# A change to a kernel

A Trainium2 kernel in raw Bass. Each change is traced through the code before it is run; then its result is given, and at the end why.

## The inputs

The reference program's inputs, by name, type and shape:

~~~text
x: float32 [2, 256, 128]
ctx_1024: float32 [2, 512, 128]
L0_attn_W1: float32 [128, 384]
L0_attn_b1: float32 [384]
L0_attn_Wp: float32 [128, 128]
L0_attn_bp: float32 [128]
L0_xattn_g1: float32 [128]
L0_xattn_b1: float32 [128]
L0_xattn_g2: float32 [128]
L0_xattn_b2: float32 [128]
L0_xattn_Wq: float32 [128, 1024]
L0_xattn_Wkv: float32 [128, 2048]
L0_xattn_Wout: float32 [1024, 128]
L0_ffn_ln1_w: float32 [128]
L0_ffn_ln2_w: float32 [128]
L0_ffn_Wq: float32 [128, 128]
L0_ffn_bq: float32 [128]
L0_ffn_Wk: float32 [128, 32]
L0_ffn_bk: float32 [32]
L0_ffn_Wv: float32 [128, 32]
L0_ffn_bv: float32 [32]
L0_ffn_qn_w: float32 [8]
L0_ffn_kn_w: float32 [8]
L0_ffn_Wg: float32 [8, 8]
L0_ffn_bg: float32 [8]
L0_ffn_Wo: float32 [128, 128]
L0_ffn_bo: float32 [128]
L0_ffn_Wr: float32 [128, 8]
L0_ffn_br: float32 [8]
L0_ffn_W1: float32 [8, 128, 512]
L0_ffn_b1: float32 [8, 512]
L0_ffn_W2: float32 [8, 256, 128]
L0_ffn_b2: float32 [8, 128]
~~~

## The kernel

This version passes the check below. Parts that the changes do not touch are left out, as marked.

~~~python
import concourse.bass as bass
from concourse import mybir
from contextlib import ExitStack
F = mybir.dt.float32
R = mybir.dt.float32r
ACT = mybir.ActivationFunctionType
ALU = mybir.AluOpType
X = mybir.AxisListType.X
P = 128
NEG = -2.0 ** 100
KB = 1024
B, S, D, SC = 2, 256, 128, 512
NT = B * S // P
# ... lines 14 to 18 left out
NE, HID = 8, 256
# ... lines 20 to 26 left out
def decoder_layer(nc, d_a, d_x, d_ctx, d_cols, d_wkv, d_wq, d_wout, d_g, d_we1, d_we2, d_be, d_out):
    ctx = ExitStack()
    with ctx:
        def sem(name):
            return ctx.enter_context(nc.semaphore(name))
# ... lines 32 to 36 left out
        xs = at("xs", NT * D, F, 2112)
# ... lines 38 to 81 left out
        ps = ctx.enter_context(nc.psum_tensor("ps", [P, 8, 512], F))
        def bank(n, a=0, b=512):
            return ps[:, n, a:b]
        idR = cR[:, 0:P]
        up = cR[:, P:2 * P]
        low = cR[:, 2 * P:3 * P]
        def attn_buffers(tag, o_qst, o_kst, o_vp, o_pt, o_ots, o_otok, o_ott, o_qs, o_ks, o_h, kgroups):
            a = Attn()
            a.s_qsplit, a.s_ksplit = sem(tag + "q_split"), sem(tag + "k_split")
# ... lines 91 to 97 stand in the diff
            a.qst = at(tag + "qst", 4 * 512, R, o_qst)
            a.kst = at(tag + "kst", 2048, R, o_kst)
            a.vh = 4 * kgroups
            a.vp = at(tag + "vpad", NT * a.vh * 32, F, o_vp)
            a.pt = [at(f"{tag}pt{i}", 2048, F, o_pt[i]) for i in range(3)]
            a.ots = at(tag + "ots", 1024, F, o_ots)
# ... lines 104 to 110 left out
        a1 = attn_buffers("sa_", LAT + 24 * KB, LAT + 32 * KB, LAT + 40 * KB,
                          [LAT, LAT + 8 * KB, LAT + 16 * KB], o_ot + 4 * KB,
                          o_q, o_q + 2 * KB, LAT, LAT + 8 * KB, LAT + 16 * KB, 4)
# ... lines 114 to 117 left out
        a2 = attn_buffers("ga_", f0, f0 + 8 * KB, e2 + 2 * KB, [f1, f1 + 8 * KB, f2],
                          f2 + 8 * KB, f2 + 12 * KB, f2 + 14 * KB, e1 + 8 * KB, e2, e1 + 5 * KB, 1)
# ... lines 120 to 124 left out
        w1r = at("w1_raw", NE * 512, F, o_kch)
        w1h = at("w1_hi", NE * 512, R, o_kcl)
        w1l = at("w1_lo", NE * 512, R, o_vc)
        w2r = at("w2_raw", NE * 256, F, o_klh)
        w2h = at("w2_hi", NE * 256, R, o_kll)
        w2l = at("w2_lo", NE * 256, R, o_vl)
# ... lines 131 to 133 left out
        xmh = [at("xm_hi0", NE * S, R, o_klh + 8 * KB), at("xm_hi1", NE * S, R, f1)]
        xml = [at("xm_lo0", NE * S, R, o_vl + 8 * KB), at("xm_lo1", NE * S, R, f1 + 8 * KB)]
# ... lines 136 to 141 left out
        lg = at("logits", 3 * NT * NE, F, sc + 6 * KB)
        mk = at("mask", NT * NE, F, sc + 6 * KB + 512)
# ... lines 144 to 153 left out
        s_ldA, s_ldx, s_ldc, s_ldv, s_ldk, s_ldq, s_ldo = (sem(n) for n in (
            "ld_self_attn", "ld_x", "ld_ctx", "ld_wv", "ld_wk", "ld_wq", "ld_wout"))
        s_ldg, s_ldb, s_ld1, s_ld2, s_store = (sem(n) for n in ("ld_ffn", "ld_be", "ld_w1", "ld_w2", "store"))
        s_c0, s_const, s_zero, s_constR = (sem(n) for n in ("const0", "const", "zeroed", "const_r_ready"))
        s_dv, s_ac, s_po = sem("dve_chain"), sem("act_chain"), sem("pool_chain")
        s_vhi, s_vlo, s_khi, s_klo = (sem(n) for n in ("wv_hi", "wv_lo", "wk_hi", "wk_lo"))
        s_cst, s_crs, s_cln, s_cT, s_cTh, s_cTl = (sem(n) for n in (
            "ctx_stats", "ctx_rstd", "ctx_ln", "ctx_T", "ctxT_hi_ready", "ctxT_ready"))
        s_qkv, s_h = sem("qkv"), sem("h")
        s_vch, s_vev, s_kch, s_kev, s_kdn = (sem(n) for n in (
            "v_chunk", "v_evacuated", "k_chunk", "k_hi_done", "k_done"))
        s_OtT, s_ott, s_pj, s_x1p = (sem(n) for n in ("o_T", "o_T_sb", "proj", "x_pre"))
        s_st, s_rs, s_xn = sem("ln_stats"), sem("ln_rstd"), sem("ln_done")
        s_lnT, s_lnTf, s_lnTs = sem("lat_T"), sem("lat_T_sb"), sem("lat_T_split")
        s_lch, s_lhi, s_llo = sem("lat_chunk"), sem("lat_hi"), sem("lat_done")
        s_S, s_mx, s_ex, s_tr, s_cpA, s_cpD, s_pv, s_oev = (sem(n) for n in (
            "x_scores", "x_max", "x_exp", "x_transposed", "x_copied_act", "x_copied_dve", "x_pv", "x_o_evacuated"))
        s_rc, s_rcT, s_rcS, s_R, s_on, s_xo, s_xadd = (sem(n) for n in (
            "x_recip", "x_recip_T", "x_recip_sb", "x_recip_bcast", "x_normed", "x_out", "x_added"))
        s_q1, s_q1h, s_q1l = sem("q_chunk"), sem("q_hi_done"), sem("q_done")
        s_w1h, s_w1l, s_w2h, s_w2l = (sem(n) for n in ("w1_hi_done", "w1_lo_done", "w2_hi_done", "w2_lo_done"))
        s_g = {n: sem("g_" + n) for n in (
            "x2T", "x2Tsb", "ss", "rstd", "qkv", "h", "sq", "rms", "OtT", "ott", "gl", "gpre", "e", "gated", "gT",
# ... lines 177 to 194 left out
        def _(sp):
# ... lines 196 to 206 left out
            sp.dma_start(wbe[0:NE, :], d_be).then_inc(s_ldb, 16)
            for b in range(B):
                sp.wait_ge(s_g["v"], 2 * b + 2)
                sp.dma_start(d_out[:, S * b:S * b + S], xs[:, S * b:S * b + S]).then_inc(s_store, 16)
            sp.wait_ge(s_store, 16 * B)
        @block.gpsimd
        def _(pool):
# ... lines 214 to 230 left out
            for e in range(NE):
# ... lines 232 to 241 left out
            pool.wait_ge(s_w1l, NE)
# ... lines 243 to 258 left out
        def q_transposes(pe, a, b, bk, s_done):
            for g in range(4):
                for i in range(2):
                    pe.transpose(ps[:, bk + g // 2, 256 * (g % 2) + P * i:256 * (g % 2) + P * i + P],
                                 a.qs[:, (2 * b + i) * 512 + P * g:(2 * b + i) * 512 + P * g + P],
                                 ident[:, :]).then_inc(s_done, 1)
        def pe_stacks(pe, a, b, bq, bk):
            kg = a.kg
            if b == 0:
                pe.wait_ge(s_zero, 2 if a is a1 else 5)
            pe.wait_ge(a.s_qsplit, b + 1)
            q_transposes(pe, a, b, bq, a.s_T)
            pe.wait_ge(a.s_ksplit, b + 1)
            for g in range(kg):
                for i in range(2):
# ... lines 274 to 283 stand in the diff
            return a.s_E, 2 * (r - 1) + hf + 1
        def pe_scores(pe, a, r):
            b, kind = ROUNDS[r]
            if r % 3 == 0:
                pe.wait_ge(a.s_q_ev, b + 1)
                pe.wait_ge(a.s_k_ev, b + 1)
            tok = 256 * b
            n = 4 if kind == 0 else 2
# ... lines 292 to 298 stand in the diff
                              up.unsqueeze(1).to_broadcast([P, n, P]), start=True, stop=False,
                              skip_group_check=True)
                for m in range(n):
                    g = m if kind == 0 else 2 * (kind - 1) + m
                    q0 = 512 * g + tok + (0 if kind == 0 else P)
                    k0 = 512 * g + tok
                    for j in quads:
                        s = slice(32 * j, 32 * j + 32)
                        last = pe.matmul(ps[:, j, w * m:w * m + w], a.qst[s, q0:q0 + P], a.kst[s, k0:k0 + w],
                                         start=False, stop=True, skip_group_check=True)
                last.then_inc(a.s_S, 1)
        def pe_maxrows(pe, a, b, bk):
            pe.wait_ge(a.s_nm, b + 1)
            q_transposes(pe, a, b, bk, a.s_q2T)
# ... lines 313 to 319 stand in the diff
            q1 = tok + (P if kind == 0 else 0)
            for hf in range(2):
                pe.wait_ge(*free_scoresT(a, r, hf))
                quads = (2 * hf, 2 * hf + 1)
                for j in quads:
                    pe.matmul(ps[:, j, :].rearrange("p (n w) -> p n w", n=n)[:, :, 0:P], idR,
                              low.unsqueeze(1).to_broadcast([P, n, P]), start=True, stop=False,
                              skip_group_check=True)
                for m in range(n):
# ... lines 329 to 331 left out
                    for j in quads:
                        s = slice(32 * j, 32 * j + 32)
                        last = pe.matmul(ps[:, j, w * m:w * m + w], a.kst[s, k0:k0 + P], a.qst[s, q0:q0 + w],
                                         start=False, stop=True, skip_group_check=True)
                last.then_inc(a.s_ST, 1)
        def pe_scores_shared(pe, a, r):
            b, kind = ROUNDS[r]
            if kind == 0:
                pe.wait_ge(a.s_q_ev, b + 1)
                pe.wait_ge(a.s_k_ev, 4 * b + 4)
            n = 4 if kind == 0 else 2
# ... lines 343 to 350 stand in the diff
                    q0 = 512 * g + 256 * b + (0 if kind == 0 else P)
                    j0 = 0 if kind == 0 else 2 * m
                    pe.matmul(ps[:, bk, :].rearrange("p (n w) -> p n w", n=n)[:, :, w - P:w], idR,
                              up.unsqueeze(1).to_broadcast([P, n, P]), start=True, stop=False,
                              skip_group_check=True)
                    last = pe.matmul(ps[:, bk, :].rearrange("p (n w) -> p n w", n=n), a.qst[:, q0:q0 + P],
                                     kk[:, j0:j0 + n, 0:w], start=False, stop=True, skip_group_check=True)
                last.then_inc(a.s_S, 1)
# ... lines 359 to 365 stand in the diff
            t0 = P if kind == 0 else 0
            qq = a.qst[:, :].rearrange("p (g t) -> p g t", g=4)
            for hf in range(2):
                pe.wait_ge(*free_scoresT(a, r, hf))
                for j in (2 * hf, 2 * hf + 1):
                    k0 = 1024 * b + 256 * j + t0
                    out = ps[:, j, :].rearrange("p (n w) -> p n w", n=n)
# ... lines 373 to 378 left out
        def pe_values(pe, a, b, half):
            pe.wait_ge(a.s_E, 2 * (3 * b + 2 + half))
            if half == 0:
                pe.wait_ge(a.s_vp, b + 1 if a is a2 else 1)
                if b > 0:
                    pe.wait_ge(a.s_O, 2 * b)
            short = a.pt[(3 * b) % 3]
            long = a.pt[(3 * b + 1 + half) % 3]
            for m in range(2):
                g = 2 * half + m
                for t, (buf, c0, w) in enumerate(((long, 256 * m, 256), (short, P * g, P))):
                    for j in range(4):
                        head = (4 * g + j) if a.kg > 1 else j
                        v0 = ((2 * b + t) * a.vh + head) * 32
                        last = pe.matmul(ps[32 * j:32 * j + 32, 4 + half, 256 * m + 256 - w:256 * m + 256],
                                         a.vp[:, v0:v0 + 32], buf[:, 512 * j + c0:512 * j + c0 + w],
# ... lines 395 to 401 stand in the diff
                    last = pe.transpose(ps[:, 4 + i, P * g:P * g + P], a.ots[:, c:c + P], ident[:, :])
                last.then_inc(a.s_OT, 1)
# ... lines 404 to 412 stand in the diff
                act.wait_ge(a.s_T, 16 + 4 * a.kg)
            if r == 3:
                act.wait_ge(a.s_PV, 2)
            for hf in range(2):
                act.wait_ge(a.s_ST, 2 * r + hf + 1)
                nc.scalar.activation(a.pt[r % 3][:, 1024 * hf:1024 * hf + 1024],
                                     ps[:, 2 * hf:2 * hf + 2, :].rearrange("p a b -> p (a b)"),
                                     ACT.Exp).then_inc(a.s_E, 1)
        def dve_max(dve, a, r, v, need):
# ... lines 422 to 424 left out
            for hf in range(2):
                dve.wait_ge(a.s_S, 2 * r + hf + 1)
                jj = slice(2 * hf, 2 * hf + 2)
                if a is a2:
                    src = ps[:, jj, :].rearrange("p j (g w) -> p (j g) w", g=4 if kind == 0 else 2)
                    g0 = 2 * hf if kind == 0 else 2 * (kind - 1) + hf
                    dst = st[:, 128 + 16 * t + 4 * g0:128 + 16 * t + 4 * g0 + (8 if kind == 0 else 4)]
                elif kind == 0:
                    src = ps[:, jj, :].rearrange("p j (g w) -> p j g w", g=4)
                    dst = nmf[:, t, :, jj].rearrange("p g j -> p j g")
                else:
                    src = ps[:, jj, :].rearrange("p j (g w) -> p j g w", g=2)
                    dst = nmf[:, t, 2 * (kind - 1):2 * kind, jj].rearrange("p g j -> p j g")
                dve.tensor_reduce(dst, src, X, ALU.max, negate=True).then_inc(a.s_max, 1)
            if kind == 2:
                dve.wait_ge(a.s_max, 2 * r + 2)
# ... lines 441 to 446 left out
        def dve_norm(dve, a, b, v, need):
            for i in range(2):
                t = 2 * b + i
                dve.wait_ge(a.s_OT, t + 1)
                src = ps[:, 4 + i, :].rearrange("p (h c) -> p h c", c=32)
                n = v(dve.reciprocal(st[:, 192 + 16 * t:208 + 16 * t], src[:, :, HD]))
                need(n)
                dve.tensor_tensor(a.otok[:, P * t:P * t + P].rearrange("p (h c) -> p h c", c=HD),
                                  src[:, :, 0:HD],
                                  st[:, 192 + 16 * t:208 + 16 * t].unsqueeze(2).to_broadcast([P, 16, HD]),
                                  ALU.mult).then_inc(a.s_O, 1)
        @block.tensor
        def _(pe):
# ... lines 460 to 478 left out
            pe_stacks(pe, a1, 0, 0, 2)
            pe_stacks(pe, a1, 1, 4, 6)
            pe.wait_ge(s_constR, 2)
            def v_chunk(n):
                t, half = n // 2, n % 2
                if n == 0:
                    pe.wait_ge(s_vlo, 1)
                    pe.wait_ge(a1.s_q_ev, 2)
                    pe.wait_ge(a1.s_k_ev, 2)
                if n >= 4:
                    pe.wait_ge(s_vev, n - 3)
                c = slice(1024 + 512 * half, 1536 + 512 * half)
# ... lines 491 to 498 left out
            pe.wait_ge(s_vev, 16)
            pe_maxrows(pe, a1, 0, 4)
            pe_maxrows(pe, a1, 1, 6)
            def k_chunk(n):
# ... lines 503 to 509 stand in the diff
                tt = slice(SC * b, SC * b + SC)
                three(bank(6 + n % 2), wkvh[:, cc], wkvl[:, cc], cTh[:, tt], cTl[:, tt]).then_inc(s_kch, 1)
            kn = 0
            def k_chunks(m):
# ... lines 514 to 537 left out
            for t in range(NT):
                pe.wait_ge(a1.s_O, t + 1)
# ... lines 540 to 553 left out
            for n, (kind, c) in enumerate(LCH):
# ... lines 555 to 563 left out
                elif kind == "k":
                    cc = slice(P * c, P * c + P)
                    three(bank(bk), wkvh[:, cc], wkvl[:, cc], lnTh[:, :], lnTl[:, :]).then_inc(s_lch, 1)
                else:
                    t, half = c // 2, c % 2
                    w = slice(1024 + 512 * half, 1536 + 512 * half)
# ... lines 570 to 572 left out
            def f_x2T(b, bk):
                pe.wait_ge(s_xn, 2 * NT + 2 * (b + 1))
                for i in range(2):
                    t = 2 * b + i
                    last = pe.transpose(bank(bk, P * i, P * i + P), xs[:, P * t:P * t + P], ident[:, :])
                last.then_inc(g["x2T"], 1)
            def f_qkv(b, bk):
                pe.wait_ge(g["x2Tsb"], b + 1)
# ... lines 581 to 626 left out
            def x_values(s):
# ... lines 628 to 635 left out
                for kt in range(KT):
                    for hh in range(2):
# ... lines 638 to 644 left out
                        last = pe.matmul(ps[64 * hh:64 * hh + 64, 7, 0:P], v, pT[:, p0:p0 + P],
                                         start=(kt == 0), stop=(kt == KT - 1))
                last.then_inc(s_pv, 1)
            def x_recip_rows(b, n, bk):
                pe.wait_ge(s_rc, 4 * b + n + 1)
                for i in range(2):
                    k = 32 * b + 16 * i + 4 * n
                    last = pe.transpose(ps[0:4, bk, P * i:P * i + P], rc[:, k:k + 4], ident[:, :])
                last.then_inc(s_rcT, 1)
            def x_recip_spread(b, n, bk):
                pe.wait_ge(s_rcS, 4 * b + n + 1)
                for m in range(2):
                    for hh in range(2):
                        last = pe.matmul(ps[64 * hh:64 * hh + 64, bk, 256 * m:256 * m + 256],
# ... lines 659 to 661 left out
            def x_slot(s):
# ... lines 663 to 675 left out
                elif what[0] == "rc":
                    x_recip_rows(what[1], what[2], 7)
                    bank7_read = (s_rcS, 4 * what[1] + what[2] + 1)
                elif what[0] == "R":
                    x_recip_spread(what[1], what[2], 7)
                    bank7_read = (s_on, 4 * what[1] + what[2] + 1)
                elif what[0] == "x2T":
                    f_x2T(0, 7)
                    bank7_read = (g["x2Tsb"], 1)
# ... lines 685 to 715 left out
            def f_mm(b, lhs, w, n, bk, s_done):
                for i in range(2):
                    t = 2 * b + i
                    last = pe.matmul(bank(bk, n * i, n * i + n), lhs[:, P * t:P * t + P], w,
                                     start=(i == 0), stop=True, skip_group_check=True)
# ... lines 721 to 728 stand in the diff
                pe.wait_ge(g["ott"], b + 1)
                if b == 0:
                    pe.wait_ge(g["h"], 4)
                else:
                    pe.wait_ge(g["lgr"], 1)
# ... lines 734 to 740 left out
            def f_h2T(b):
                pe.wait_ge(g["h2"], 2 * b + 2)
                f_T(b, h2, 6, g["h2T"])
            def f_logits(b):
                pe.wait_ge(g["h2Ts"], b + 1)
                f_mm(b, h2T, wG[:, G_WR:G_WR + NE], NE, 7, g["lg"])
            def f_mkT(b):
                pe.wait_ge(g["mk"], b + 1)
                for i in range(2):
                    t = 2 * b + i
                    last = pe.transpose(ps[0:NE, 6, P * i:P * i + P], mk[:, NE * t:NE * t + NE], ident[:, :])
                last.then_inc(g["mkT"], 1)
            def f_spread(b, j):
                bk = (2 if b == 0 else 6) + j % 2
                if j == 0:
                    pe.wait_ge(g["mkTs"], 2 * b + 2)
                    if b == 0:
                        pe.wait_ge(a2.s_E, 12)
# ... lines 759 to 762 left out
                for ee in range(2):
                    e = 2 * j + ee
                    last = pe.matmul(bank(bk, S * ee, S * ee + S), idR[0:NE, e:e + 1].to_broadcast([NE, P]),
                                     mkR[0:NE, S * b:S * b + S], start=(ee == 0), stop=True,
# ... lines 767 to 779 left out
            def bias_u(t):
                pe.wait_ge(g["be"], 2)
                tt = slice(P * t, P * t + P)
                pe.matmul(bank(t), mkR[0:NE, tt], beh[0:NE, :], start=False, stop=False)
                pe.matmul(bank(t), mkR[0:NE, tt], bel[0:NE, :], start=False, stop=True).then_inc(g["u"], 1)
            def f_b2(b):
                if b == 0:
                    pe.wait_ge(a2.s_O, 4)
                else:
                    pe.wait_ge(g["yr"], 2)
                f_mm(b, mkT[0:NE, :], wbe[0:NE, 512:640], P, 5, g["b2"])
            def act_T(t):
                pe.wait_ge(g["act"], t + 1)
                bk = (2 if t < 2 else 6) + t % 2
                if t >= 2:
                    pe.wait_ge(g["mb"], 8)
                for k in range(2):
# ... lines 797 to 803 stand in the diff
                if t == 1:
# ... lines 805 to 811 stand in the diff
                        w0 = slice(1024 * k + 512 * half, 1024 * k + 512 * half + 512)
                        for aa, ww in ((acTh, w2h), (acTh, w2l), (acTl, w2h)):
                            last = pe.matmul(bank(4 - 4 * (t % 2) + half), aa[:, a0], ww[:, w0],
                                             start=(n == 0), stop=(n == 5))
                            n += 1
                    last.then_inc(g["y"], 1)
            pe_stacks(pe, a2, 0, 4, 6)
# ... lines 819 to 821 left out
            pe.wait_ge(a2.s_k_ev, 4)
            f_x2T(1, 6)
            pe_scores_shared(pe, a2, 2)
            pe.wait_ge(s_xadd, 2)
            f_qkv(1, 7)
            pe_maxrows(pe, a2, 0, 4)
            pe_scoresT_shared(pe, a2, 0)
            pe_scoresT_shared(pe, a2, 1)
# ... lines 830 to 843 stand in the diff
            pe_scoresT_shared(pe, a2, 4)
            f_wo(0)
            pe_scoresT_shared(pe, a2, 5)
            f_h2T(0)
            pe_values(pe, a2, 1, 0)
            f_logits(0)
# ... lines 850 to 864 left out
            for t in range(2):
                for e in range(4, NE):
                    experts_u(e, t)
                bias_u(t)
            f_gT(1)
# ... lines 870 to 895 stand in the diff
        @block.scalar
        def _(act):
            A = nc.scalar
            n_ac = [0]
# ... lines 900 to 905 left out
            act.dma_start(xs[:, :], d_x).then_inc(s_ldx, 16)
# ... lines 907 to 918 left out
            A.activation(wkvh[:, 1024:2048], wkv[:, 1024:2048], ACT.Copy).then_inc(s_vhi, 1)
# ... lines 920 to 922 left out
            for b in range(B):
                act.wait_ge(s_h, 2 * b + 2)
                m = slice(32 * b, 32 * b + 32)
                A.activation(qs[:, m, 0, :].bitcast(R), hv[:, m, 0, :], ACT.Copy,
                             scale=HD ** -0.5).then_inc(s_kev, 1)
                A.activation(ks[:, m, 0, :].bitcast(R), hv[:, m, 1, :], ACT.Copy).then_inc(s_kev, 1)
# ... lines 929 to 933 left out
            A.activation(wkvh[:, 0:1024], wkv[:, 0:1024], ACT.Copy).then_inc(s_khi, 1)
            for b in range(B):
                act.wait_ge(a1.s_T, 16 * b + 8)
                A.activation(a1.qst[:, :].rearrange("p (g t) -> p g t", g=4)[:, :, 256 * b:256 * b + 256],
                             ps[:, 4 * b:4 * b + 2, :].rearrange("p a (g t) -> p (a g) t", g=2),
                             ACT.Copy).then_inc(a1.s_q_ev, 1)
            act.wait_ge(s_zero, 3)
            A.activation(a1.vp[:, :].rearrange("p (n c) -> p n c", c=32)[:, :, 0:HD], hv[:, :, 2, :],
                         ACT.Copy).then_inc(a1.s_vp, 1)
            for n in range(16):
                t, half = n // 2, n % 2
                act.wait_ge(s_vch, n + 1)
                A.activation(vc[:, 1024 * t + 512 * half:1024 * t + 512 * half + 512], bank(4 + n % 4),
                             ACT.Copy).then_inc(s_vev, 1)
# ... lines 948 to 950 left out
            def k_hi(m):
                nonlocal kn
                for _ in range(m):
                    c, b = kn // 2, kn % 2
                    act.wait_ge(s_kch, kn + 1)
                    A.activation(kch[:, (b * NP + c) * SC:(b * NP + c + 1) * SC], bank(6 + kn % 2),
                                 ACT.Copy).then_inc(s_khi, 1)
# ... lines 958 to 966 left out
            A.activation(a1.ott[:, :], bank(0), ACT.Copy).then_inc(s_ott, 1)
# ... lines 968 to 975 left out
            A.activation(lnTh[:, :], lnT[:, :], ACT.Copy).then_inc(s_lnTs, 1)
            for n, (kind, c) in enumerate(LCH):
                act.wait_ge(s_lch, n + 1)
                bk = n % 8
                if kind == "q":
                    if n == 0:
                        act.wait_ge(s_pj, 1)
                    A.activation(qh[:, S * c:S * c + S], bank(bk, 0, S), ACT.Copy, scale=XD ** -0.5).then_inc(s_lhi, 1)
                elif kind == "k":
                    A.activation(klh[:, :].rearrange("p (b c t) -> p b c t", b=B, c=NP)[:, :, c, :],
                                 bank(bk).rearrange("p (b t) -> p b t", b=B), ACT.Copy).then_inc(s_lhi, 1)
                else:
                    t, half = c // 2, c % 2
                    A.activation(vl[:, 1024 * t + 512 * half:1024 * t + 512 * half + 512], bank(bk),
                                 ACT.Copy).then_inc(s_lhi, 1)
            def x_exp(s):
                for u in range(2):
# ... lines 993 to 1000 left out
                    A.activation(pr[:, slot * 768:slot * 768 + 768],
                                 ps[:, 2 * u:2 * u + 2, :].rearrange("p a b -> p (a b)")[:, 0:768],
                                 ACT.Exp, bias=negmax[:, (2 * s + u) % 8:(2 * s + u) % 8 + 1],
                                 accum_out=psums[:, k:k + 1]).then_inc(s_ex, 1)
            def x_copy(s):
# ... lines 1006 to 1009 left out
                A.activation(pT[:, p0:p0 + 512], bank(5), ACT.Copy).then_inc(s_cpA, 1)
            def act_recip_rows(b, n, bk):
                act.wait_ge(s_rcT, 4 * b + n + 1)
                A.activation(recT[0:4, :], ps[0:4, bk, 0:256], ACT.Copy).then_inc(s_rcS, 1)
            def x_slot(s):
                what = SLOT.get(s, ("",))
                if what[0] == "q":
# ... lines 1017 to 1019 left out
                    A.activation(qh[:, S * c:S * c + S], bank(7, 0, S), ACT.Copy,
                                 scale=XD ** -0.5).then_inc(s_q1h, 1)
                elif what[0] == "x2T":
                    f_x2T(0, 7)
                elif what[0] == "rc":
# ... lines 1025 to 1034 left out
            def f_rms(b):
                act.wait_ge(s_xn, 2 * NT + 2 * b + 2)
                squares(b, xs, rq[:, 320 * b:320 * b + 256])
                rstd(st[:, 40 + 2 * b:42 + 2 * b], st[:, 36 + 2 * b:38 + 2 * b], 1.0 / D, e6).then_inc(g["rstd"], 1)
            def f_x2T(b, bk):
                act.wait_ge(g["x2T"], b + 1)
                act.wait_ge(s_w2l, 4)
                A.activation(x2T[:, S * b:S * b + S], bank(bk, 0, S), ACT.Copy,
                             scale=cols[:, C_L1:C_L1 + 1]).then_inc(g["x2Tsb"], 1)
# ... lines 1044 to 1050 left out
            def f_hi(b):
                act.wait_ge(g["ss"], b + 1)
                m = slice(2 * b, 2 * b + 2)
                A.activation(qs2[:, m, :, 0, :].bitcast(R), hq[:, m, 0:16, :], ACT.Copy,
                             scale=HD ** -0.5).then_inc(g["hi"], 1)
                A.activation(ks2[:, m, :, 0, :].bitcast(R), hq[:, m, 16:20, :], ACT.Copy).then_inc(g["hi"], 1)
                act.wait_ge(s_zero, 6)
# ... lines 1058 to 1067 stand in the diff
                return A.activation(dst[:, S * b:S * b + S], bank(bk, 0, S), ACT.Copy, **kw).then_inc(s_out, 1)
            def f_gate(b):
                act.wait_ge(g["gpre"], b + 1)
                A.activation(gat[:, S * b:S * b + S], gat[:, S * b:S * b + S], ACT.Exp,
                             scale=-1.0).then_inc(g["e"], 1)
# ... lines 1073 to 1077 left out
            def f_h2T(b):
                act.wait_ge(g["h2T"], b + 1)
                link(A.activation(h2T[:, S * b:S * b + S], bank(6, 0, S), ACT.Copy, scale=cols[:, C_L2:C_L2 + 1]))
                A.activation(h2h[:, S * b:S * b + S], h2T[:, S * b:S * b + S], ACT.Copy).then_inc(g["h2Ts"], 1)
            def f_mkT(b):
                act.wait_ge(g["mkT"], b + 1)
                A.activation(mkR[0:NE, S * b:S * b + S], ps[0:NE, 6, 0:S], ACT.Copy).then_inc(g["mkTs"], 1)
                A.activation(mkT[0:NE, S * b:S * b + S], ps[0:NE, 6, 0:S], ACT.Copy).then_inc(g["mkTs"], 1)
# ... lines 1086 to 1088 left out
            def act_hi(t):
                act.wait_ge(g["actT"], t + 1)
                A.activation(acTh[:, HID * t:HID * t + HID], bank((2 if t < 2 else 6) + t % 2, 0, 256),
                             ACT.Copy).then_inc(g["acTh"], 1)
            def mask_rows(b, j):
                act.wait_ge(g["bc"], 4 * b + j + 1)
                if 4 * b + j >= 2:
                    act.wait_ge(g["xm"], 4 * b + j - 1)
# ... lines 1097 to 1106 stand in the diff
                    last = A.activation(prod[:, k:k + P], bank(4 - 4 * (t % 2) + e // 4, P * (e % 4), P * (e % 4) + P),
                                        ACT.Copy, scale=mk[:, NE * t + e:NE * t + e + 1])
                    if e % 4 == 3:
                        last.then_inc(g["yr"], 1)
            for s in range(NS):
# ... lines 1112 to 1117 left out
                if s == 27:
                    act.wait_ge(s_w1l, NE)
                    f_rms(0)
                if s == 29:
                    f_head_rms(0)
                if s == 30:
# ... lines 1124 to 1130 stand in the diff
            act_maxrows(act, a2, 0, 4)
            act_exp(act, a2, 0)
            f_head_rms(1)
# ... lines 1134 to 1140 stand in the diff
            act_exp(act, a2, 3)
            f_copy(0, g["gT"], fT, 6, g["gTs"])
            act_exp(act, a2, 4)
            f_rms3(0)
            act_exp(act, a2, 5)
            f_h2T(0)
            act.wait_ge(s_ldb, 16)
            A.activation(beh[0:NE, :], wbe[0:NE, 0:512], ACT.Copy).then_inc(g["be"], 1)
            f_mkT(0)
            for j in range(3):
                mask_rows(0, j)
            f_copy(1, g["OtT"], a2.ott, 6, g["ott"])
            mask_rows(0, 3)
            f_gate(1)
# ... lines 1155 to 1178 stand in the diff
            V = nc.vector
            n_dv = [0]
            def v(ins):
                n_dv[0] += 1
                ins.then_inc(s_dv, 1)
# ... lines 1184 to 1250 left out
            def k_stack_ev(a, b, bk):
                kg = a.kg
                dve.wait_ge(a.s_T, (8 + 2 * kg) * (b + 1))
                if a is a2:
                    dve.wait_ge(s_zero, 7)
                    for j in range(4):
                        s = slice(32 * j, 32 * j + 32)
                        k0 = 1024 * b + 256 * j
                        V.tensor_copy(a.kst[s, k0:k0 + 256], ps[s, bk, 0:256]).then_inc(a.s_k_ev, 1)
                    return
                V.tensor_copy(a.kst[:, :].rearrange("p (g t) -> p g t", g=kg)[:, :, 256 * b:256 * b + 256],
                              ps[:, bk:bk + 2, :].rearrange("p a (g t) -> p (a g) t", g=2)).then_inc(a.s_k_ev, 1)
            k_stack_ev(a1, 0, 2)
            k_stack_ev(a1, 1, 6)
            dve.wait_ge(s_khi, 1)
            V.tensor_tensor(wkvl[:, 0:1024], wkv[:, 0:1024], wkvh[:, 0:1024].bitcast(F),
# ... lines 1267 to 1272 stand in the diff
                for _ in range(m):
                    c, b = kn // 2, kn % 2
                    dve.wait_ge(s_khi, kn + 2)
                    kk = slice((b * NP + c) * SC, (b * NP + c + 1) * SC)
# ... lines 1277 to 1293 stand in the diff
            def ln_stats(k, src, t0=0, t1=NT):
                dve.wait_ge(s_st, k) if k else dve.wait_ge(s_cst, 2)
                stats(src, range(t0, t1), s_st, mv)
            def ln_apply(k, src, dst, s_done, t0=0, t1=NT):
                dve.wait_ge(s_rs, k + 1)
                for t in range(t0, t1):
                    V.tensor_scalar(dst[:, P * t:P * t + P], src[:, P * t:P * t + P], mv[:, t, 0:1],
                                    st[:, 32 + t:33 + t], ALU.subtract, ALU.mult).then_inc(s_done, 1)
            def layernorm(k, src, dst, s_done):
                ln_stats(k, src)
                ln_apply(k, src, dst, s_done)
            dve.wait_ge(s_ldx, 16)
            n = v(V.tensor_tensor(xs[:, :].rearrange("p (t d) -> p t d", t=NT),
                                  xs[:, :].rearrange("p (t d) -> p t d", t=NT),
# ... lines 1308 to 1310 left out
            n = v(V.tensor_tensor(xs[:, :], bank(1), xs[:, :], ALU.add))
            need(n)
            layernorm(0, xs, xs, s_xn)
            dve.wait_ge(s_xn, NT)
            layernorm(1, xs, ln, s_xn)
# ... lines 1316 to 1330 left out
            def x_max(s):
                for u in range(2):
# ... lines 1333 to 1336 left out
                    V.tensor_reduce(negmax[:, k:k + 1],
                                    ps[:, 2 * u:2 * u + 2, :].rearrange("p a b -> p (a b)")[:, 0:768],
# ... lines 1339 to 1360 left out
            def x_add(b, bk):
                dve.wait_ge(s_xo, b + 1)
                V.tensor_tensor(xs[:, S * b:S * b + S], bank(bk, 0, S), xs[:, S * b:S * b + S],
                                ALU.add).then_inc(s_xadd, 1)
            def x_slot(s):
# ... lines 1366 to 1372 left out
                elif what[0] == "R":
                    x_norm(what[1], what[2], 7)
                elif what[0] == "qkv":
# ... lines 1376 to 1445 left out
            def f_gated(b):
# ... lines 1447 to 1453 left out
                return v(V.tensor_tensor(pair(x3, b), pair(xs, b), both(wG[:, G_BO:G_BO + P]), ALU.add))
# ... lines 1455 to 1459 left out
            def f_h2(b):
# ... lines 1461 to 1465 left out
                v(V.tensor_tensor(xs[:, w], xs[:, w], x3[:, w], ALU.add))
            def f_router(b):
                l3 = lg[:, 16 * b:16 * b + 16].rearrange("p (t e) -> p t e", t=2)
                l4 = lg[:, 32 + 16 * b:48 + 16 * b].rearrange("p (t e) -> p t e", t=2)
                top, pick = st[:, 88 + 2 * b:90 + 2 * b], st[:, 92 + 2 * b:94 + 2 * b]
                dve.wait_ge(g["lg"], b + 1)
                V.tensor_tensor(l3, bank(7, 0, 16).rearrange("p (t e) -> p t e", t=2),
                                wG[:, G_BR:G_BR + NE].unsqueeze(1).to_broadcast([P, 2, NE]), ALU.add
                                ).then_inc(g["lgr"], 1)
                dve.wait_ge(g["lgr"], b + 1)
                n = v(V.tensor_reduce(top, l3, X, ALU.max))
                need(n)
                n = v(V.tensor_tensor(l4, l3, top.unsqueeze(2).to_broadcast([P, 2, NE]), ALU.is_equal))
                need(n)
                n = v(V.tensor_tensor(l3, l4, wG[:, G_RK:G_RK + NE].unsqueeze(1).to_broadcast([P, 2, NE]), ALU.mult))
                need(n)
                n = v(V.tensor_reduce(pick, l3, X, ALU.max))
                need(n)
                V.tensor_tensor(mk[:, 16 * b:16 * b + 16].rearrange("p (t e) -> p t e", t=2), l3,
                                pick.unsqueeze(2).to_broadcast([P, 2, NE]), ALU.is_equal).then_inc(g["mk"], 1)
                w = slice(S * b, S * b + S)
                dve.wait_ge(g["h2Ts"], b + 1)
                V.tensor_tensor(h2l[:, w], h2T[:, w], h2h[:, w].bitcast(F), ALU.subtract).then_inc(g["low"], 1)
# ... lines 1489 to 1494 left out
            def gated_u(t):
                w = slice(HID * t, HID * t + HID)
                dve.wait_ge(g["eu"], t + 1)
                n = v(V.tensor_scalar(sg[:, w], sg[:, w], 1.0, None, ALU.add))
                need(n)
                n = v(V.reciprocal(sg[:, w], sg[:, w]))
                need(n)
                V.tensor_tensor(actf[:, w], bank(t, 0, 256), sg[:, w], ALU.mult).then_inc(g["act"], 1)
# ... lines 1503 to 1507 left out
            def f_b2(b):
                w = slice(S * b, S * b + S)
                dve.wait_ge(g["b2"], b + 1)
                V.tensor_tensor(xs[:, w], bank(5, 0, S), xs[:, w], ALU.add).then_inc(g["b2r"], 1)
            def choose(t):
                dve.wait_ge(g["yr"], 2 * t + 2)
                V.tensor_reduce(yv[:, P * t:P * t + P],
                                prod[:, 1024 * (t % 2):1024 * (t % 2) + 1024].rearrange("p (e d) -> p d e", e=NE),
# ... lines 1516 to 1518 left out
                return v(V.tensor_tensor(xs[:, P * t:P * t + P], xs[:, P * t:P * t + P], yv[:, P * t:P * t + P],
                                         ALU.add))
            n_rope = 0
            for s in range(NS):
# ... lines 1523 to 1532 left out
                if s == 19:
                    dve.wait_ge(s_xadd, 1)
                    ln_stats(2, xs, 0, 2)
                if s == 20:
                    ln_apply(2, xs, xs, s_xn, 0, 2)
# ... lines 1538 to 1550 left out
            k_stack_ev(a2, 0, 6)
            x_add(1, 7)
            dve.wait_ge(s_xadd, 2)
            ln_stats(3, xs, 2, 4)
            dve_max(dve, a2, 0, v, need)
# ... lines 1556 to 1578 stand in the diff
            for j in range(4):
                f_masked(0, j)
            f_gate_in(1)
            n = f_gated(1)
# ... lines 1583 to 1593 stand in the diff
            f_masked(1, 2)
            f_masked(1, 3)
            n = choose(1)
# ... lines 1597 to 1606 stand in the diff
            need(n)
            ln_stats(5, xs, 2, 4)
            ln_apply(5, xs, xs, g["v"], 2, 4)
def kernel(**inputs):
    import numpy as np
# ... lines 1612 to 1636 left out
    d_g = np.concatenate([
# ... lines 1638 to 1640 left out
        rows(np.arange(NE, 0, -1).astype(f32))], 1)
    col = np.stack([a["L0_xattn_g1"], a["L0_xattn_b1"], a["L0_xattn_g2"], a["L0_xattn_b2"], a["L0_ffn_ln1_w"],
                    a["L0_ffn_ln2_w"], np.full(P, 1e-5, f32), np.full(P, 1e-6, f32)], 1)
    arrays = {
# ... lines 1645 to 1647 left out
        "d_we2": a["L0_ffn_W2"].reshape(NE, 2, P, D).transpose(2, 1, 0, 3).reshape(P, -1),
# ... lines 1649 to 1658 left out
~~~

## The check

Each version is built for the chip and then run in the instruction-level simulator with its race detector on. The run must end, and the outputs must be finite and agree with the reference within bounds. A version can fail by a data race, a semaphore race, a deadlock, NaN or inf, wrong values, a read of memory that it has not written, or a refusal by the build. The simulator fills memory that was never written with NaN and refuses most reads of bytes that still belong to an earlier tile.

## Change 1, to the kernel above

~~~diff
--- before.py
+++ after.py
@@ -91,7 +91,8 @@
             a.s_T, a.s_q_ev, a.s_k_ev = sem(tag + "transposed"), sem(tag + "q_ready"), sem(tag + "k_ready")
             a.s_vp = sem(tag + "v_padded")
             a.s_S, a.s_max, a.s_nm = sem(tag + "scores"), sem(tag + "max_taken"), sem(tag + "negmax_split")
-            a.s_q2T, a.s_q2 = sem(tag + "q_with_max_T"), sem(tag + "q_with_max_ready")
+            a.s_q2T, a.s_q2a, a.s_q2d = (sem(tag + n) for n in (
+                "q_with_max_T", "q_with_max_ready_act", "q_with_max_ready_dve"))
             a.s_ST, a.s_E, a.s_PV = sem(tag + "scores_t"), sem(tag + "exp_done"), sem(tag + "pv_done")
             a.s_ots, a.s_OT, a.s_O = sem(tag + "o_copied"), sem(tag + "o_untransposed"), sem(tag + "o_normed")
             a.kg = kgroups
@@ -274,10 +275,6 @@
                     pe.transpose(ps[:, bk + g // 2, 256 * (g % 2) + P * i:256 * (g % 2) + P * i + P],
                                  a.ks[:, ((2 * b + i) * kg + g) * P:((2 * b + i) * kg + g + 1) * P],
                                  ident[:, :]).then_inc(a.s_T, 1)
-        def free_scores(a, r, hf):
-            if r == 3 and a is a2:
-                return a.s_E, 5 + hf
-            return (a.s_max, 2 * (r - 1) + hf + 1) if r else None
         def free_scoresT(a, r, hf):
             if r % 3 == 0 and (r == 0 or a is a2):
                 return a.s_max, (11 if a is a1 else 5 + 2 * r) + hf
@@ -292,7 +289,7 @@
             w = 512 // n
             for hf in range(2):
                 if r > 0:
-                    pe.wait_ge(*free_scores(a, r, hf))
+                    pe.wait_ge(a.s_max, 2 * (r - 1) + hf + 1)
                 quads = (2 * hf, 2 * hf + 1)
                 for j in quads:
                     pe.matmul(ps[:, j, :].rearrange("p (n w) -> p n w", n=n)[:, :, w - P:w], idR,
@@ -313,7 +310,8 @@
         def pe_scoresT(pe, a, r):
             b, kind = ROUNDS[r]
             if kind == 0:
-                pe.wait_ge(a.s_q2, b + 1)
+                pe.wait_ge(a.s_q2a, b + 1)
+                pe.wait_ge(a.s_q2d, b + 1)
             tok = 256 * b
             n = 4 if kind == 0 else 2
             w = 512 // n
@@ -343,8 +341,10 @@
             w = 512 // n
             kk = a.kst[:, 1024 * b:1024 * b + 1024].rearrange("p (j t) -> p j t", j=4)
             for hf in range(2):
-                if r > 0:
-                    pe.wait_ge(*free_scores(a, r, hf))
+                if r == 3:
+                    pe.wait_ge(a.s_E, 5 + hf)
+                elif r > 0:
+                    pe.wait_ge(a.s_max, 2 * (r - 1) + hf + 1)
                 for m in range(2):
                     bk = 2 * hf + m
                     g = bk if kind == 0 else 2 * (kind - 1) + hf
@@ -359,7 +359,8 @@
         def pe_scoresT_shared(pe, a, r):
             b, kind = ROUNDS[r]
             if kind == 0:
-                pe.wait_ge(a.s_q2, b + 1)
+                pe.wait_ge(a.s_q2a, b + 1)
+                pe.wait_ge(a.s_q2d, b + 1)
             n = 4 if kind == 0 else 2
             w = 512 // n
             g0 = 0 if kind == 0 else 2 * (kind - 1)
@@ -395,7 +396,7 @@
                                          start=(t == 0), stop=(t == 1), skip_group_check=True)
             last.then_inc(a.s_PV, 1)
         def pe_untranspose(pe, a, b):
-            pe.wait_ge(a.s_ots, b + 1)
+            pe.wait_ge(a.s_ots, 2 * b + 2)
             for i in range(2):
                 for g in range(4):
                     c = 512 * (g // 2) + 256 * (g % 2) + P * i
@@ -404,9 +405,12 @@
         def act_maxrows(act, a, b, bk):
             act.wait_ge(a.s_q2T, 8 * (b + 1))
             act.wait_ge(a.s_S, 6 * (b + 1))
-            nc.scalar.activation(a.qst[:, :].rearrange("p (g t) -> p g t", g=4)[:, :, 256 * b:256 * b + 256],
-                                 ps[:, bk:bk + 2, :].rearrange("p a (g t) -> p (a g) t", g=2),
-                                 ACT.Copy).then_inc(a.s_q2, 1)
+            nc.scalar.activation(a.qst[:, :].rearrange("p (g t) -> p g t", g=4)[:, 0:2, 256 * b:256 * b + 256],
+                                 ps[:, bk, :].rearrange("p (g t) -> p g t", g=2), ACT.Copy).then_inc(a.s_q2a, 1)
+        def dve_maxrows(dve, a, b, bk):
+            dve.wait_ge(a.s_q2T, 8 * (b + 1))
+            dve.tensor_copy(a.qst[:, :].rearrange("p (g t) -> p g t", g=4)[:, 2:4, 256 * b:256 * b + 256],
+                            ps[:, bk + 1, :].rearrange("p (g t) -> p g t", g=2)).then_inc(a.s_q2d, 1)
         def act_exp(act, a, r):
             if r == 0 and a is a1:
                 act.wait_ge(a.s_q2T, 16)
@@ -503,7 +507,8 @@
                 c, b = n // 2, n % 2
                 if n == 0:
                     pe.wait_ge(s_klo, 1)
-                    pe.wait_ge(a1.s_q2, 2)
+                    pe.wait_ge(a1.s_q2a, 2)
+                    pe.wait_ge(a1.s_q2d, 2)
                 if n >= 2:
                     pe.wait_ge(s_kdn, n - 1)
                 cc = slice(P * c, P * c + P)
@@ -721,8 +726,9 @@
                 last.then_inc(s_done, 1)
             def f_OtT(b):
                 pe.wait_ge(a2.s_O, 2 * b + 2)
-                pe.wait_ge(a2.s_k_ev, 8)
-                if b == 1:
+                if b == 0:
+                    pe.wait_ge(g["x2Tsb"], 2)
+                else:
                     pe.wait_ge(g["mkTs"], 2)
                 f_T(b, a2.otok, 6, g["OtT"])
             def f_gate(b):
@@ -797,7 +803,7 @@
                     last = pe.transpose(bank(bk, P * k, P * k + P),
                                         actf[:, HID * t + P * k:HID * t + P * k + P], ident[:, :])
                 last.then_inc(g["actT"], 1)
-            def experts_y(t):
+            def experts_y(t, halves=(0, 1)):
                 pe.wait_ge(g["acTl"], t + 1)
                 if t % 2 == 0:
                     pe.wait_ge(g["b2r"], t // 2 + 1)
@@ -805,7 +811,7 @@
                     pe.wait_ge(g["act"], 2)
                 if t >= 2:
                     pe.wait_ge(g["yr"], 2 * (t - 1))
-                for half in range(2):
+                for half in halves:
                     n = 0
                     for k in range(2):
                         a0 = slice(HID * t + P * k, HID * t + P * k + P)
@@ -830,14 +836,15 @@
             pe_scoresT_shared(pe, a2, 2)
             pe_values(pe, a2, 0, 0)
             pe_values(pe, a2, 0, 1)
+            pe.wait_ge(a2.s_E, 6)
+            pe_stacks(pe, a2, 1, 0, 2)
             pe_untranspose(pe, a2, 0)
-            pe.wait_ge(a2.s_O, 2)
-            pe_stacks(pe, a2, 1, 4, 6)
             pe_scores_shared(pe, a2, 3)
             f_OtT(0)
             pe_scores_shared(pe, a2, 4)
             f_gate(0)
             pe_scores_shared(pe, a2, 5)
+            pe.wait_ge(a2.s_O, 2)
             pe_maxrows(pe, a2, 1, 4)
             pe_scoresT_shared(pe, a2, 3)
             f_gT(0)
@@ -870,26 +877,28 @@
             f_b2(0)
             f_wo(1)
             act_T(0)
+            experts_y(0, (0,))
+            f_h2T(1)
+            experts_y(0, (1,))
+            f_logits(1)
             act_T(1)
-            f_h2T(1)
-            experts_y(0)
-            f_logits(1)
-            experts_y(1)
             f_mkT(1)
+            experts_y(1, (0,))
             for j in range(2):
                 f_spread(1, j)
+            experts_y(1, (1,))
             for j in range(4):
                 for e in range(2 * j, 2 * j + 2):
                     experts_u(e, 2)
                 if j < 2:
                     f_spread(1, j + 2)
             bias_u(2)
+            f_b2(1)
             for e in range(NE):
                 experts_u(e, 3)
                 if e == 5:
                     act_T(2)
             bias_u(3)
-            f_b2(1)
             experts_y(2)
             act_T(3)
             experts_y(3)
@@ -1058,10 +1067,10 @@
                 A.activation(a2.vp[:, :].rearrange("p (t n c) -> p t n c", t=NT, c=32)[:, m, :, 0:HD],
                              a2.h[:, :].rearrange("p (t n d) -> p t n d", t=NT, d=HD)[:, m, 20:24, :],
                              ACT.Copy).then_inc(a2.s_vp, 1)
-            def f_qst(b):
+            def f_qst(b, bk):
                 act.wait_ge(a2.s_T, 10 * b + 8)
                 A.activation(a2.qst[:, :].rearrange("p (g t) -> p g t", g=4)[:, :, 256 * b:256 * b + 256],
-                             ps[:, 4:6, :].rearrange("p a (g t) -> p (a g) t", g=2),
+                             ps[:, bk:bk + 2, :].rearrange("p a (g t) -> p (a g) t", g=2),
                              ACT.Copy).then_inc(a2.s_q_ev, 1)
             def f_copy(b, s_in, dst, bk, s_out, **kw):
                 act.wait_ge(s_in, b + 1)
@@ -1097,10 +1106,10 @@
                     act.wait_ge(g["xml"], 4 * b + j - 1)
                 A.activation(mkB[:, 512 * (j % 2):512 * (j % 2) + 512], bank((2 if b == 0 else 6) + j % 2),
                              ACT.Copy).then_inc(g["mb"], 1)
-            def mask_y(t):
+            def mask_y(t, halves):
                 if t >= 2:
                     act.wait_ge(g["sum"], t - 1)
-                for e in range(NE):
+                for e in (e for e in range(NE) if e // 4 in halves):
                     if e % 4 == 0:
                         act.wait_ge(g["y"], 2 * t + e // 4 + 1)
                     k = 1024 * (t % 2) + P * e
@@ -1124,7 +1133,7 @@
                     f_hi(0)
             x_copy(NS - 1)
             act_recip_rows(1, 3, 0)
-            f_qst(0)
+            f_qst(0, 4)
             ln_rstd(3, 2, 4)
             f_rms(1)
             f_x2T(1, 6)
@@ -1134,7 +1143,7 @@
             act_exp(act, a2, 1)
             f_hi(1)
             act_exp(act, a2, 2)
-            f_qst(1)
+            f_qst(1, 0)
             f_copy(0, g["OtT"], a2.ott, 6, g["ott"])
             f_gate(0)
             act_maxrows(act, a2, 1, 4)
@@ -1155,24 +1164,26 @@
             gate_u(0)
             gate_u(1)
             f_copy(1, g["gT"], fT, 6, g["gTs"])
+            act_hi(0)
             f_rms3(1)
-            act_hi(0)
+            f_h2T(1)
+            mask_y(0, (0, 1))
             act_hi(1)
-            f_h2T(1)
-            mask_y(0)
             f_mkT(1)
             mask_rows(1, 0)
             mask_rows(1, 1)
-            mask_y(1)
+            mask_y(1, (0,))
             mask_rows(1, 2)
+            mask_y(1, (1,))
             mask_rows(1, 3)
             ln_rstd(4, 0, 2)
             gate_u(2)
             act_hi(2)
             gate_u(3)
-            mask_y(2)
+            mask_y(2, (0,))
             act_hi(3)
-            mask_y(3)
+            mask_y(2, (1,))
+            mask_y(3, (0, 1))
             ln_rstd(5, 2, 4)
         @block.vector
         def _(dve):
@@ -1267,6 +1278,8 @@
                             ALU.subtract).then_inc(s_klo, 1)
             for r in range(6):
                 dve_max(dve, a1, r, v, need)
+            dve_maxrows(dve, a1, 0, 4)
+            dve_maxrows(dve, a1, 1, 6)
             kn = 0
             def k_lo(m):
                 nonlocal kn
@@ -1277,17 +1290,19 @@
                     V.tensor_tensor(kcl[:, kk], bank(6 + kn % 2), kch[:, kk].bitcast(F),
                                     ALU.subtract).then_inc(s_kdn, 1)
                     kn += 1
-            def ots(a, b):
-                dve.wait_ge(a.s_PV, 2 * b + 2)
+            def ots(a, b, half):
+                dve.wait_ge(a.s_PV, 2 * b + half + 1)
                 if b > 0:
                     dve.wait_ge(a.s_OT, 2 * b)
-                V.tensor_copy(a.ots[:, :], ps[:, 4:6, :].rearrange("p a b -> p (a b)")).then_inc(a.s_ots, 1)
+                V.tensor_copy(a.ots[:, 512 * half:512 * half + 512], bank(4 + half)).then_inc(a.s_ots, 1)
             k_lo(6)
-            ots(a1, 0)
+            ots(a1, 0, 0)
+            ots(a1, 0, 1)
             k_lo(2)
             dve_norm(dve, a1, 0, v, need)
             k_lo(6)
-            ots(a1, 1)
+            ots(a1, 1, 0)
+            ots(a1, 1, 1)
             k_lo(1)
             dve_norm(dve, a1, 1, v, need)
             k_lo(1)
@@ -1556,23 +1571,27 @@
             ln_apply(3, xs, xs, s_xn, 2, 4)
             dve_max(dve, a2, 1, v, need)
             dve_max(dve, a2, 2, v, need)
+            dve_maxrows(dve, a2, 0, 4)
             f_h(1, 7)
             n_rope = f_rope(1)
             f_squares(1, n_rope)
             f_scale(1)
             f_low(1)
-            ots(a2, 0)
+            ots(a2, 0, 0)
+            ots(a2, 0, 1)
+            k_stack_ev(a2, 1, 2)
             dve_norm(dve, a2, 0, v, need)
-            k_stack_ev(a2, 1, 6)
             dve_max(dve, a2, 3, v, need)
             dve_max(dve, a2, 4, v, need)
             f_gate_in(0)
             dve_max(dve, a2, 5, v, need)
+            dve_maxrows(dve, a2, 1, 4)
             n = f_gated(0)
             f_x3(0, n)
             f_h2(0)
             f_router(0)
-            ots(a2, 1)
+            ots(a2, 1, 0)
+            ots(a2, 1, 1)
             dve_norm(dve, a2, 1, v, need)
             dve.wait_ge(g["be"], 1)
             V.tensor_tensor(bel[0:NE, :], wbe[0:NE, 0:512], beh[0:NE, :].bitcast(F), ALU.subtract).then_inc(g["be"], 1)
@@ -1583,11 +1602,11 @@
             gated_u(0)
             f_b2(0)
             f_x3(1, n)
-            gated_u(1)
             act_low(0)
             f_h2(1)
+            gated_u(1)
+            f_router(1)
             act_low(1)
-            f_router(1)
             choose(0)
             f_masked(1, 0)
             f_masked(1, 1)
@@ -1597,10 +1616,10 @@
             need(n)
             ln_stats(4, xs, 0, 2)
             gated_u(2)
+            f_b2(1)
+            ln_apply(4, xs, xs, g["v"], 0, 2)
             act_low(2)
-            ln_apply(4, xs, xs, g["v"], 0, 2)
             gated_u(3)
-            f_b2(1)
             act_low(3)
             choose(2)
             n = choose(3)
~~~

### Trace

**Step 1, inventory.**
- Attention semaphores: `s_q2` becomes `s_q2a` (ACT) and `s_q2d` (DVE).
- `free_scores` is removed. `pe_scores` and `pe_scores_shared` carry its waits inline.
- `pe_scoresT`, `pe_scoresT_shared` and `k_chunk(0)` wait on both new semaphores.
- `pe_untranspose` waits `s_ots >= 2*b+2`, and `ots` copies one half (bank 4 or 5) per call.
- `act_maxrows` copies groups 0:2 from `bk`. The new `dve_maxrows` copies groups 2:4 from `bk+1`.
- `f_OtT(0)` waits `x2Tsb >= 2` instead of `k_ev >= 8`.
- The second a2 stack moves from banks 4, 5, 6 to banks 0, 1, 2, ahead of `pe_untranspose(a2, 0)`. The `s_O >= 2` wait moves before `pe_maxrows(a2, 1, 4)`. `f_qst` takes a bank.
- `experts_y` and `mask_y` take halves. The PE, ACT and DVE tails are reordered, and `f_b2(1)` is earlier.

**Step 2, names and operands.** Does anyone still use `s_q2` or `free_scores`? All printed uses are changed: of `s_q2` in two scoresT functions, `k_chunk`, `act_maxrows`; of `free_scores` in `pe_scores` and `pe_scores_shared`. `q_transposes` puts g=0,1 in `bk` and g=2,3 in `bk+1`. The source `ps[:, bk+1, :]` as [P,2,256] matches the destination `[:, 2:4, 256*b:256*b+256]`. A DVE copy from fp32 PSUM to an R tile in SBUF is a legal read of PSUM, with one PSUM input. One semaphore more per attention stays, by the printed names, below the 256 on the core, of which some are reserved.

**Step 3, `dve_maxrows` has no `s_S` wait. Can it overwrite `qst` while PE still reads it for scores?** For a1 it follows `dve_max` r=0..5, whose last wait is `s_S >= 12`. For a2 b=0 it follows `dve_max` 0, 1, 2 (`s_S >= 6`), and for b=1 rounds 3, 4, 5 (`s_S >= 12`). A queue waits in program order, so every scores matmul of that b has finished. The earlier ACT write of `qst` reached PE through `s_q_ev` before those scores, so the two writes are ordered too.

**Step 4, banks after maxrows.** ACT reads bank 4 and DVE bank 5 for b=0 (6 and 7 for a1 b=1), so there is no shared bank. `pe_values` writes 4 and 5 after scoresT, which waits both `q2a` and `q2d >= b+1`. `k_chunk(0)` writes 6 and 7 after both reach 2. For a2 b=1 both reach 2 before `scoresT_shared(3)`, which precedes `pe_values(a2, 1, 0)`.

**Step 5, can DVE hang in `dve_maxrows`?** In a1, PE needs `s_vev 16` (ACT only) and `s_nm`, given by `dve_max` already issued. In a2 b=0, DVE stops before `f_h(1, 7)`, while PE must pass `f_qkv(1, 7)` first. If `f_qkv` waited on DVE midway, that would be a cycle. Its body is left out; the printed part waits `x2Tsb >= 2`, which ACT supplies from `f_x2T(1, 6)` with no need of `f_h(1)`. Two tiles of 24 heads of 8 columns are 384 columns and fit one bank, so no printed line calls for a mid-way evacuation. In a2 b=1, PE waits `s_O 2` from `dve_norm(a2, 0)`, earlier on DVE, and `s_nm 2` from `dve_max 5`. ACT reaches `act_maxrows` after `f_gate(0)`, fed by `f_gate_in(0)`, also earlier. No cycle is seen.

**Step 6, split `ots`.** First trip: b=0 half 0 waits PV 1, half 1 waits PV 2, and `s_ots` becomes 2. PE waits 2. Last: b=1 waits PV 3 and 4, with `s_OT >= 2` before either write, and `s_ots` becomes 4; PE waits 4. While DVE reads bank 4, PE writes only bank 5. The next `pe_values` also waits `s_O >= 2`.

**Step 7, second a2 stack in banks 0..2.** Those banks held scoresT rounds 0..2. `pe.wait_ge(a2.s_E, 6)` means all six exps have read them. `s_T` goes 10 to 18 (q) to 20 (k); `f_qst(1, 0)` waits 18 and reads 0, 1, and `k_stack_ev(a2, 1, 2)` waits 20 and reads 2. PE writes bank 2 while ACT may read 0, 1: different banks. `pe_scores_shared(a2, 3)` waits `q_ev 2` and `k_ev 8` before overwriting. The new `s_T` of 20 needs q/k splits from `f_low(1)` and `f_hi(1)`, both ahead of `ots(a2, 0, ·)` and `act_exp(a2, 2)`. DVE takes `k_stack_ev` before `dve_norm`, matching PE's order.

**Step 8, removed `s_O` and `k_ev` waits.** `pe_untranspose` writes 4, 5 after both ots copies. `pe_maxrows(a2, 1, 4)` is preceded by `pe.wait_ge(a2.s_O, 2)`, so `dve_norm` has read them. Bank 6 in `f_OtT(0)` last held `f_x2T(1, 6)`, read before `x2Tsb` reaches 2; the first k stack was covered by `k_ev 4`. For b=1, `mkTs 2` covers it.

**Step 9, tail, t=0 and 1.** `experts_y(0, (0,))` needs `acTl 1` and `b2r 1`. DVE runs `gated_u(0)`, `f_b2(0)`, `f_x3(1)`, `act_low(0)`; ACT runs the gT copy, then `act_hi(0)`; PE did `f_wo(1)` and `act_T(0)`. This advances. `f_h2T(1)` needs `f_h2(1)`, which needs `f_rms3(1)`, right after `act_hi(0)`. ACT's `f_h2T(1)` precedes `mask_y(0, (0, 1))`, so `f_logits(1)` is fed. `act_T(1)` waits `act 2` from `gated_u(1)`, before DVE's wait on `lg 2`. `act_hi(1)`, `f_router(1)` and `act_low(1)` follow; then `y(1)` half 0 gets `acTl 2` and `act 2`, so banks 0, 1 are free.

**Step 10, interleaved masks.** PE: y count 3, spreads (1,0) and (1,1), y count 4, u(2) with spreads 2 and 3. ACT: rows 0, 1, then y 3, rows 2, y 4, rows 3. Rows 2 needs the spread that comes after y 4 on PE, and y 4 on PE needs no ACT item after rows 2. DVE passes `choose(0)` on `yr 2` and feeds u(2) with `f_masked(1, 0)`. The order holds. u(2) and u(3) overwrite banks 2, 3 only after `acTl 1` and `2`.

**Step 11, `f_b2(1)` earlier.** It writes bank 5 after `yr >= 2`, hence after `mask_y(0)`. Its `mkT` columns come after `f_spread(1, 0)`, which waited `mkTs 4`. DVE reads it after `gated_u(2)`, and `y(2)` waits `b2r 2`. `xs` from `f_h2(1)` is fenced by later `need(n)` waits. `choose(2)` follows `yr 6`, hence `y(2)`, hence `b2r 2`.

**Step 12, t=2, 3.** `mask_y(2, (0,))` waits `sum 1` and y 5. `act_hi(3)` waits `act_T(3)`, which follows all of `experts_y(2)`; `gate_u(3)` is before it. Then y 6, then `mask_y(3)` with `sum 2`; `y(3)` needs `acTl 4` and `yr 4` only. It ends. Address overlaps of `prod`, `actf` and `sg` stand in omitted lines, so nothing is claimed of them.

**Step 13, weighing.** No fault follows from the printed lines. The riskiest new access is the DVE write of `qst` without its own score wait, closed by `dve.wait_ge(a.s_S, 2 * r + hf + 1)` in the preceding `dve_max`. Next is the stack in banks 0..2, closed by `pe.wait_ge(a2.s_E, 6)`. The residue is the unseen `f_qkv` body and unseen addresses. The forecast is a pass.

Verdict before the run: it passes the check (chance of passing: 86 in 100).

### Result

The version passed the check.

## Why change 1 passed

A near version failed with a semaphore race:

~~~text
SemaphoreRace: DVE (I-3936) increments semaphore 110:sa_q_with_max_ready from 2 to 3 and is not ordered after PE (I-490)'s wait for it >= 2, which can be met by Activation (I-3136) (incremented it to 2) and also by this update: on hardware the wait may pass after either.
~~~

From that version to this one:

~~~diff
--- before.py
+++ after.py
@@ -92,5 +92,6 @@
             a.s_vp = sem(tag + "v_padded")
             a.s_S, a.s_max, a.s_nm = sem(tag + "scores"), sem(tag + "max_taken"), sem(tag + "negmax_split")
-            a.s_q2T, a.s_q2 = sem(tag + "q_with_max_T"), sem(tag + "q_with_max_ready")
+            a.s_q2T, a.s_q2a, a.s_q2d = (sem(tag + n) for n in (
+                "q_with_max_T", "q_with_max_ready_act", "q_with_max_ready_dve"))
             a.s_ST, a.s_E, a.s_PV = sem(tag + "scores_t"), sem(tag + "exp_done"), sem(tag + "pv_done")
             a.s_ots, a.s_OT, a.s_O = sem(tag + "o_copied"), sem(tag + "o_untransposed"), sem(tag + "o_normed")
@@ -310,5 +311,6 @@
             b, kind = ROUNDS[r]
             if kind == 0:
-                pe.wait_ge(a.s_q2, 2 * b + 2)
+                pe.wait_ge(a.s_q2a, b + 1)
+                pe.wait_ge(a.s_q2d, b + 1)
             tok = 256 * b
             n = 4 if kind == 0 else 2
@@ -358,5 +360,6 @@
             b, kind = ROUNDS[r]
             if kind == 0:
-                pe.wait_ge(a.s_q2, 2 * b + 2)
+                pe.wait_ge(a.s_q2a, b + 1)
+                pe.wait_ge(a.s_q2d, b + 1)
             n = 4 if kind == 0 else 2
             w = 512 // n
@@ -404,9 +407,9 @@
             act.wait_ge(a.s_S, 6 * (b + 1))
             nc.scalar.activation(a.qst[:, :].rearrange("p (g t) -> p g t", g=4)[:, 0:2, 256 * b:256 * b + 256],
-                                 ps[:, bk, :].rearrange("p (g t) -> p g t", g=2), ACT.Copy).then_inc(a.s_q2, 1)
+                                 ps[:, bk, :].rearrange("p (g t) -> p g t", g=2), ACT.Copy).then_inc(a.s_q2a, 1)
         def dve_maxrows(dve, a, b, bk):
             dve.wait_ge(a.s_q2T, 8 * (b + 1))
             dve.tensor_copy(a.qst[:, :].rearrange("p (g t) -> p g t", g=4)[:, 2:4, 256 * b:256 * b + 256],
-                            ps[:, bk + 1, :].rearrange("p (g t) -> p g t", g=2)).then_inc(a.s_q2, 1)
+                            ps[:, bk + 1, :].rearrange("p (g t) -> p g t", g=2)).then_inc(a.s_q2d, 1)
         def act_exp(act, a, r):
             if r == 0 and a is a1:
@@ -505,5 +508,6 @@
                 if n == 0:
                     pe.wait_ge(s_klo, 1)
-                    pe.wait_ge(a1.s_q2, 4)
+                    pe.wait_ge(a1.s_q2a, 2)
+                    pe.wait_ge(a1.s_q2d, 2)
                 if n >= 2:
                     pe.wait_ge(s_kdn, n - 1)
~~~

The easiest place to break is the hand-over of `a.qst` to `pe_scoresT`, now written by two engines. ACT writes groups 0:2, DVE writes groups 2:4, and `pe_maxrows(pe, a1, 0, 4)` and `pe_maxrows(pe, a1, 1, 6)` are issued together, so neither engine's b=1 copy has to wait for the other's b=0 copy.

In the near version both copies incremented `a.s_q2`, and round 0 waited for 2. That 2 could be one increment from each engine or both from one of them. The message shows that the wait had more than one way to be met: Activation took `sa_q_with_max_ready` to 2, DVE took it from 2 to 3, and nothing ordered the DVE update after PE's wait or after the increments that the wait counted. Which b those instructions belong to is not printed. If ACT made both increments, PE could read groups 2:4 before DVE wrote them. That outcome was not run.

In this version `pe.wait_ge(a.s_q2a, b + 1)` counts only ACT and `pe.wait_ge(a.s_q2d, b + 1)` counts only DVE. Each engine increments its own semaphore in b order, so each value has one meaning. The original kernel was protected because ACT alone wrote all four groups and incremented `s_q2`. The deciding rule is that an increment which a wait does not count, and which can stand in for one that it counts, must be ordered after the wait or after the increments that it counts; the message reports a case with neither order.

On a chip. No chip run of this version is shown, and a pass in the simulator leaves that open.

The trace in hindsight. The forecast was right. Step 4 came nearest to the deciding point by requiring both `q2a` and `q2d >= b+1`, but no step asked why two semaphores are needed or what one shared count would allow. Step 3 correctly closed the missing score wait: round 5 waits up to 12 and round 2 up to 6.

Step 6 is false in "While DVE reads bank 4, PE writes only bank 5": after both `pe_values` calls PE may run `pe_stacks(pe, a2, 1, 0, 2)`, which writes banks 0, 1 and 2. Bank 4 is still avoided. Step 4 is false in "`k_chunk(0)` writes 6 and 7": `bank(6 + n % 2)` gives bank 6 for `k_chunk(0)`, and bank 7 is written by `k_chunk(1)`, later in the same queue, so the wait still covers both.

Step 5 rested on the unseen `f_qkv` body, step 12 left addresses open, and step 11 leaned on partly unseen chains. The pass settles these for the simulator's check only.

To carry over. When one engine's copy is split between two engines and the waiter counts completions over several batches, check whether one engine's next-batch increment can stand in for the other's missing one. If it can, a shared count does not prove that both halves are done.
